# A change to a kernel

A Trainium2 kernel in raw Bass. Each change is traced through the code before it is run; then its result is given, and at the end why.

## The inputs

From the reference program:

~~~python
kernel_name = 'mk_flamingo_gated_d2_seqx_r8_65da0b'
~~~

The reference program's inputs, by name, type and shape:

~~~text
x: float32 [32, 64, 256]
ctx_2048: float32 [32, 64, 256]
mask_Bx2048x2048_ff0: float32 [32, 256, 256]
mask_BxS2_bk0: bool [32, 64]
g_xattn: float32 [2]
g_ffn: float32 [2]
L0_xattn_Wq: float32 [64, 64]
L0_xattn_bq: float32 [64]
L0_xattn_Wk: float32 [64, 64]
L0_xattn_bk: float32 [64]
L0_xattn_Wv: float32 [64, 64]
L0_xattn_bv: float32 [64]
L0_ffn_router_w: float32 [8, 256]
L0_ffn_gate_w: float32 [8, 512, 256]
L0_ffn_up_w: float32 [8, 512, 256]
L0_ffn_down_w: float32 [8, 256, 512]
L1_ffn_gate_up_proj: float32 [4, 256, 512]
L1_ffn_down_proj: float32 [4, 256, 256]
~~~

## The kernel

This version passes the check below. Parts that the changes do not touch are left out, as marked.

~~~python
import math
from contextlib import ExitStack
import concourse.bass as bass
from concourse import mybir
F32 = mybir.dt.float32
BF16 = mybir.dt.bfloat16
F16 = mybir.dt.float16
U8 = mybir.dt.uint8
ALU = mybir.AluOpType
ACT = mybir.ActivationFunctionType
AX = mybir.AxisListType
B, S, D = 32, 64, 256
P = 128
NPAIR = B * S // P
H, DH = 8, 8
NE, NI = 8, 512
# ... lines 17 to 19 left out
KT = D // P
IB = NI // P
IB1 = NI1 // P
UNITS = 2 * NE
# ... lines 24 to 29 stand in the diff
LATE_START = 4 * ROUNDS + 3
CUT_STEP = {TAIL_STEP + 1: {0: 0, 1: 1, 2: 2, 3: 3}}
W_SCALE = 64.0
X_SCALE = 256.0
# ... lines 34 to 36 left out
class Steps:
    def __init__(self, eng, sem):
        self.eng, self.sem, self.n = eng, sem, 0
    def link(self, instruction):
        self.n += 1
        instruction.then_inc(self.sem, 1)
        self.eng.wait_ge(self.sem, self.n)
def build(nc, A, out):
    ctx = ExitStack()
    def sb(name, shape, dt):
        return ctx.enter_context(nc.sbuf_tensor(name, shape, dt))
    def sem(name):
        return ctx.enter_context(nc.semaphore(name))
    x_d = A["x"].rearrange("(p b) s d -> (b s) p d", b=2)
    ctx_d = A["ctx_2048"].rearrange("(p b) s d -> p (b s) d", b=2)
    mask_d = A["mask_Bx2048x2048_ff0"].rearrange("b (t n) m -> b n t m", t=2)
    part_d = nc.dram_tensor("part_scratch", (2, 2, 3, P, D), BF16, kind="Internal").ap()
    with ctx:
        ident = sb("ident", [P, P], F32)
        minus_half = sb("minus_half", [P, NPAIR], F32)
        gates = sb("gates", [P, 4], F32)
        gate_in = sb("gate_in", [P, 4], F32)
        x_res = sb("x_res", [P, NPAIR, D], F32)
# ... lines 60 to 70 left out
        tokw = sb("tokw", [P, NPAIR * NE], F32)
        psG = ctx.enter_context(nc.psum_tensor("psG", [P, 512], F32))
        psU = ctx.enter_context(nc.psum_tensor("psU", [P, 512], F32))
        psY = ctx.enter_context(nc.psum_tensor("psY", [P, 2, 512], F32))
        ps1 = ctx.enter_context(nc.psum_tensor("ps1", [P, 2, 256], F32))
        psT = ctx.enter_context(nc.psum_tensor("psT", [P, 512], F32))
        psV = ctx.enter_context(nc.psum_tensor("psV", [P, 512], F32))
# ... lines 78 to 84 stand in the diff
            qk_split v_split scores_done max_done bias_done exp_done p_turned0 p_turned1 p_turned2 p_turned3 stack1_loaded phi_done plo_done pv_done
            pv_evac on_ready onT_ready xn2_ready xn2T_ready xt_hi xt_split router_done
            logits_done route_exp w_ready gate_ready up_ready tanh_done
            gate_used up_used h_hi h_split down_done dve_step pool_step
# ... lines 89 to 93 left out
        w_gu = sb("w_gu", [P, 2, NE, 2, KT, NI], F16)
        w_dn = sb("w_dn", [P, 2, NE, IB, D], F16)
        w_rt = sb("w_rt", [P, KT, 2 * NE], F16)
        xT = sb("xT", [P, 2, 2, KT, FT], F16)
        early = ExitStack()
        def eb(name, shape, dt):
            return early.enter_context(nc.sbuf_tensor(name, shape, dt))
# ... lines 101 to 103 left out
        bias_v = eb("bias_v", [P, P], F32)
        tri = eb("tri", [P, NE, NE], F32)
        ctx_in = eb("ctx_in", [P, 2, D], F32)
        qk32 = eb("qk32", [P, 2, D], F32)
        rem = eb("rem", [P, 2, D], F32)
        parts = eb("parts", [P, 2, 3, D], BF16)
# ... lines 110 to 112 left out
        q_stack = eb("q_stack", [P, 2, 2, 2, 4, D], BF16)
        k_stack = eb("k_stack", [P, 2, 2, 4, D], BF16)
# ... lines 115 to 131 left out
        bias_row = p_flat[:, 3 * P:4 * P].rearrange("p (w n) -> p w n", w=2)
        bias_turn = p_flat[:, 4 * P:6 * P].rearrange("p (w n) -> p w n", w=2)
        stage_w = p32[:, :, :, :].rearrange("p a b n -> p (a b n)")[:, 0:3 * P].rearrange("p (w c) -> p w c", w=3)
        stage = [stage_t[:, m, :] for m in range(3)]
        rt_in = on[0:NE, :, :].rearrange("p t c -> p (t c)")
        early.close()
        late = ExitStack()
        def lb(name, shape, dt):
            return late.enter_context(nc.sbuf_tensor(name, shape, dt))
# ... lines 141 to 151 left out
        x3T = lb("x3T", [P, 2, KT, P], F32)
# ... lines 153 to 161 left out
        x4T = lb("x4T", [P, 2, KT, NE1, 64], F16)
# ... lines 163 to 165 left out
        d_hp = lb("d_hp", [P, 2, TILE], F16)
        d_yT = d_st[:, 1, 0:4 * P].rearrange("p (h t) -> p h t", h=2)
        late.close()
# ... lines 169 to 180 stand in the diff
        def expert_after(u):
            return u // 2 if u is not None and u % 2 else None
        def tail_pair(n):
# ... lines 184 to 188 left out
            return s[f"p_turned{g % 4}"], 16 * (g // 4 + 1)
        def low_done(g):
            return s["plo_done"], g + 1
# ... lines 192 to 222 stand in the diff
                else:
                    src = A["L0_ffn_down_w"][e].rearrange("(t p) i -> p t i", p=P)
                    dst = stage[m].rearrange("p (t i) -> p t i", t=2)
                sp.dma_start(dst, src).then_inc(s[f"stage{m}_loaded"], 16)
            def load_mask(b, slot):
                sp.dma_start(mask_in[:, slot, :, :], mask_d[b]).then_inc(s[f"mask{slot}_loaded"], 16)
            def store_parts(par, q):
# ... lines 230 to 258 stand in the diff
                sp.dma_start(d_st[:, e % 2, 0:1024].rearrange("p (t i) -> p t i", t=KT),
                             A["L1_ffn_gate_up_proj"][e].rearrange("(t p) i -> p t i", p=P)
                             ).then_inc(s[f"d{e % 2}_loaded"], 16)
                sp.dma_start(d_st[:, e % 2, 1024:1536].rearrange("p (t h) -> p t h", t=IB1),
                             A["L1_ffn_down_proj"][e].rearrange("(t p) h -> p t h", p=P)
                             ).then_inc(s[f"d{e % 2}_loaded"], 16)
            def load_late_ctx(j):
                if j >= 2:
                    sp.wait_ge(s["read_done"], j - 1)
                sp.dma_start(ctx2[:, j % 2, :, :], A["ctx_2048"].rearrange("(j u b) s d -> j (b s) u d", u=2, b=2)[j]
                             ).then_inc(s[f"cx{j % 2}_loaded"], 16)
            def open_late():
                sp.wait_ge(s["w_ready"], NPAIR)
                sp.wait_ge(s["parts_stored"], 16 * NPAIR)
                for slot in range(2):
                    sp.wait_ge(s[f"stack{slot}_loaded"], STACK_DMAS * 16 * (NPAIR // 2))
                    sp.wait_ge(s[f"ctx{slot}_loaded"], 16 * (NPAIR // 2))
                    sp.wait_ge(s[f"mask{slot}_loaded"], 16 * (B // 2))
# ... lines 277 to 289 left out
            def step(n):
                q, par = n // 2, n // 2 % 2
                ja, jb = late_at(n)
                even = n % 2 == 0
                for i in range(8):
# ... lines 295 to 300 left out
                    if even and i == 3 and 1 <= q and q + 1 < NPAIR:
                        sp.wait_ge(s[f"stack{1 - par}_loaded"], STACK_DMAS * 16 * ((q + 1) // 2))
                        store_parts(1 - par, q + 1)
                    if even and i == 2 and q + 3 < NPAIR:
                        sp.wait_ge(s["v_projected"], q + 2)
# ... lines 306 to 316 stand in the diff
                    for e in range(3):
                        load_late_weights(e)
                if n == TAIL_STEP + 1:
                    load_late_weights(3)
                if ja is not None and ja + 1 < ROUNDS:
                    load_late_ctx(ja + 1)
                if jb is not None:
# ... lines 324 to 340 stand in the diff
        @block.gpsimd
        def _(pool):
            st = Steps(pool, s["pool_step"])
            def cut_qk(q, piece):
                remain = rem[:, :, :]
                if piece == 0:
                    pool.wait_ge(s["qk_copied"], 2 * q + 2)
                    pool.wait_ge(s["parts_stored"], 16 * q)
                    st.link(pool.tensor_copy(parts[:, :, 0, :], qk32[:, :, :]))
                elif piece == 1:
                    st.link(pool.tensor_tensor(remain, qk32[:, :, :], parts[:, :, 0, :], ALU.subtract))
                elif piece == 2:
                    st.link(pool.tensor_copy(parts[:, :, 1, :], remain))
                else:
                    pool.tensor_tensor(parts[:, :, 2, :], remain, parts[:, :, 1, :], ALU.subtract
                                       ).then_inc(s["qk_split"], 1)
            def cut_v(q, piece):
# ... lines 358 to 360 left out
                if piece == 0:
                    pool.wait_ge(s["v_copied"], q + 1)
                    st.link(pool.tensor_copy(dst[0], v))
                elif piece == 1:
                    st.link(pool.tensor_tensor(remain, v, dst[0], ALU.subtract))
                elif piece == 2:
                    st.link(pool.tensor_copy(dst[1], remain))
                else:
                    pool.tensor_tensor(dst[2], remain, dst[1], ALU.subtract).then_inc(s["v_split"], 1)
            pool.memset(ident[:, :], 0.0).then_inc(s["zeroed"], 1)
# ... lines 371 to 373 left out
            pool.affine_select(out=ident[:, :], in_=ident[:, :], compare_op=ALU.not_equal, fill=1.0,
                               base=0, pattern=[[-1, P]], channel_multiplier=1).then_inc(s["consts_ready"], 1)
            pool.wait_ge(s["consts_ready"], 3)
            pool.wait_ge(s["ln01_in"], 1)
# ... lines 378 to 385 stand in the diff
            for piece in range(4):
                cut_qk(1, piece)
            pool.memset(tri[:, :, :], 1.0).then_inc(s["consts_ready"], 1)
            pool.memset(bd[:, :], 0.0).then_inc(s["bd_ready"], 1)
            pool.wait_ge(s["consts_ready"], 4)
            pool.affine_select(out=tri[:, :, :], in_=tri[:, :, :], compare_op=ALU.is_gt, fill=0.0,
                               base=0, pattern=[[1, NE], [-1, NE]], channel_multiplier=0).then_inc(s["consts_ready"], 1)
# ... lines 393 to 407 left out
            def p_low(g):
# ... lines 409 to 411 left out
                pool.tensor_tensor(p_parts[:, g % 4, 1, :, :], p32[:, g % 2, :, :], p_parts[:, g % 4, 0, :, :],
                                   ALU.subtract).then_inc(s["plo_done"], 1)
# ... lines 414 to 416 left out
            def late_low(j):
                pool.wait_ge(s["d_hi"], j + 1)
                pool.tensor_tensor(d_hp[:, 1, :], d_h, d_hp[:, 0, :], ALU.subtract).then_inc(s["d_split"], 1)
            def step(n):
                q, tail = n // 2, tail_pair(n)
                ja, jb = late_at(n)
                for i in range(8):
                    g, hp, half = 8 * n + i, i // 2, i % 2
# ... lines 425 to 437 left out
                    else:
                        u1 = unit_at(n, hp, 1)
                        if u1 is not None:
                            h_low(u1)
                    if (n % 2, i) == (1, 7) and q + 2 < NPAIR:
                        cut_qk(q + 2, 0)
                    if n % 2 == 0 and n and i < 3 and q + 1 < NPAIR:
                        cut_qk(q + 1, i + 1)
                    if n % 2 == 0 and i >= 5 and q + 1 < NPAIR:
                        cut_v(q + 1, i - 5)
                    if (n % 2, i) == (1, 0) and q + 1 < NPAIR:
                        cut_v(q + 1, 3)
            for n in steps:
# ... lines 451 to 465 stand in the diff
                    if w < 2:
                        src = src.rearrange("p (h i) -> p h i", h=4)
                        dst = w_bd[rows, w, :].rearrange("p (i b h) -> p b h i", b=2, h=4)[:, b2]
                    else:
                        dst = w_bd[rows, w, S * b2:S * b2 + S]
                    act.activation(dst, src, ACT.Copy).then_inc(s["bias_ready"], 1)
            def w_high(e, m, k):
                act.wait_ge(s["wgrp_T"], 6 * e + 2 * m + k + 1)
                act.activation(weight_part(e, m, k, 0), (psG, psU)[k][:, :], ACT.Copy, scale=W_SCALE
                               ).then_inc(s["w_hi"], 1)
            def copy_qk(n):
                act.wait_ge(s["qk_projected"], n + 1)
                act.wait_ge(s["qk_split"], n)
                act.activation(qk32[:, 0, :], psM[:, 0:D], ACT.Identity, scale=DH ** -0.5,
                               bias=bias_qs[:, 0:1]).then_inc(s["qk_copied"], 1)
                act.activation(qk32[:, 1, :], psM[:, D:2 * D], ACT.Identity,
                               bias=bias_qk[:, 1:2]).then_inc(s["qk_copied"], 1)
# ... lines 483 to 494 left out
            def x_high(q):
                tile = q // 2
                act.wait_ge(s["xn2T_ready"], q + 1)
                if tile >= 2:
                    act.wait_ge(s["up_ready"], UNITS * (tile - 1))
                at = q % 2 * P
                act.activation(xT[:, tile % 2, 0, :, at:at + P], psM[:, 0:2 * P].rearrange("p (k t) -> p k t", k=KT),
# ... lines 502 to 506 left out
            def unit_tanh(u):
                act.wait_ge(s["gate_ready"], u + 1)
                act.activation(th, psG[:, :], ACT.Tanh, scale=0.5 * G_UNSCALE).then_inc(s["tanh_done"], 1)
            def unit_high(u):
                act.wait_ge(s["up_used"], u + 1)
                if u >= 2:
                    act.wait_ge(s["down_done"], 2 * (u - 1))
                act.activation(hp_hi[:, u % 2, :], hb32[:, u % 2, :], ACT.Copy).then_inc(s["h_hi"], 1)
# ... lines 515 to 520 stand in the diff
            def late_exps(j):
                act.wait_ge(s["sc_masked"], j + 1)
                for u in range(2):
                    act.activation(pc[:, u, :], sc[:, u, :], ACT.Exp, bias=cmax[:, u:u + 1],
                                   accum_out=csum[:, u:u + 1]).then_inc(s["c_exp"], 1)
            def late_tanh(j):
                act.wait_ge(s["d_gate"], j + 1)
                act.activation(d_th, ps1[:, :, :].rearrange("p a b -> p (a b)"), ACT.Tanh,
                               scale=0.5 * G_UNSCALE).then_inc(s["d_tanh"], 1)
            def late_x_high(j):
                act.wait_ge(s["xn4T"], j + 1)
                for u in range(2):
                    act.activation(x4T[:, 0, :, :, 32 * u:32 * u + 32],
                                   psV[:, u * D:u * D + D].rearrange("p (k q e) -> p k e q", k=KT, e=NE1),
# ... lines 535 to 540 left out
            def step(n):
                q, tail = n // 2, tail_pair(n)
                ja, jb = late_at(n)
                for i in range(8):
# ... lines 545 to 552 stand in the diff
                        u0 = unit_at(n, hp, 0)
                        if u0 is not None:
                            unit_tanh(u0)
# ... lines 556 to 563 left out
                    else:
                        u1 = unit_at(n, hp, 1)
# ... lines 566 to 583 left out
        @block.tensor
        def _(pe):
            def mm(out_, lhsT, rhs, start=True, stop=True, shares_bank=False):
# ... lines 587 to 608 stand in the diff
                        src = stage[m].rearrange("p (t h) -> p t h", t=IB)[:, i, k * P:k * P + P]
                    else:
                        src = stage[2].rearrange("p (t i) -> p t i", t=2)[
                            :, i % 2, (2 * k + i // 2) * P:(2 * k + i // 2) * P + P]
                    last = pe.transpose(bank[:, i * P:i * P + P], src, ident[:, :])
                last.then_inc(s["wgrp_T"], 1)
            def project_qk(par, q):
                pe.wait_ge(s["xn_ready"], q + 1)
                pe.wait_ge(s[f"ctx{par}_loaded"], 16 * (q // 2 + 1))
                mm(psM[:, 0:D], w_bd[:, 0, :], xn[:, :])
                mm(psM[:, D:2 * D], w_bd[:, 1, :], ctx_in[:, par, :]).then_inc(s["qk_projected"], 1)
            def project_v(par, q):
                for t in range(2):
                    last = mm(psM[:, t * P:t * P + P], ctx_in[:, par, t * P:t * P + P], w_bd[:, 2, :])
                last.then_inc(s["v_projected"], 1)
            def scores(g):
                n, i = g // H, g % H
                par, b2, hp, hh = n // 2 % 2, n % 2, i // 2, i % 2
                if (n % 2, i) == (0, 0):
                    pe.wait_ge(s[f"stack{par}_loaded"], STACK_DMAS * 16 * (n // 4 + 1))
                if g >= 2:
                    pe.wait_ge(s["exp_done"], 2 * (g - 1))
                for nt in range(2):
                    last = mm(score_bank(g)[:, nt, :], q_stack[:, par, hh, b2, hp, nt * P:nt * P + P],
                              k_stack[:, par, b2, hp, :])
                last.then_inc(s["scores_done"], 1)
            def times_v(g):
                n, h = g // H, g % H
                par, b2 = n // 2 % 2, n % 2
# ... lines 638 to 642 left out
                for nt in range(2):
                    dst = psV[:, (nt * H + h) * VC:(nt * H + h + 1) * VC]
                    for i, (part, mt) in enumerate(((0, 0), (0, 1), (1, 0), (1, 1))):
                        last = mm(dst, p_turn[:, g % 4, part, nt, mt, :], v_parts[:, par, mt, b2 * H + h, :],
                                  start=(i == 0), stop=(i == 3))
                last.then_inc(s["pv_done"], 1)
            def turn_attention(pair):
                pe.wait_ge(s["on_ready"], 2 * pair + 2)
                for nt in range(2):
                    last = pe.transpose(square(nt), on[:, nt, :], ident[:, :])
                last.then_inc(s["onT_ready"], 1)
            def turn_xn2(pair):
                pe.wait_ge(s["xn2_ready"], pair + 1)
                for k in range(KT):
                    last = pe.transpose(square(k), xn[:, k * P:k * P + P], ident[:, :])
                last.then_inc(s["xn2T_ready"], 1)
            def router(q):
                at, tp = slice(q % 2 * P, q % 2 * P + P), q // 2 % 2
                pe.wait_ge(s["xt_split"], q + 1)
                for k in range(KT):
                    mm(psM[:, 0:2 * NE], xT[:, tp, 0, k, at], w_rt[:, k, :], start=(k == 0), stop=False)
                for k in range(KT):
                    last = mm(psM[:, 0:NE], xT[:, tp, 1, k, at], w_rt[:, k, 0:NE], start=False, stop=(k == KT - 1))
                last.then_inc(s["router_done"], 1)
            def unit_in(u, bank, which, done):
                tile, e, ip = u // UNITS, u % UNITS // 2, u % 2
                for ib in range(2):
                    i0 = (2 * ip + ib) * P
                    j = 0
                    for kt in range(KT):
                        for wp, xp in ((0, 0), (1, 0), (0, 1)):
                            last = mm(bank[:, ib * FT:ib * FT + FT], w_gu[:, wp, e, which, kt, i0:i0 + P],
# ... lines 675 to 696 stand in the diff
                e = eg % NE
                if t == 0:
                    pe.wait_ge(s["h_split"], u + 1)
                    if ip == 0 and eg >= 2:
                        pe.wait_ge(s["y_used"], 2 * (eg - 1))
                for ib in range(2):
                    at = ib * FT + t * P
                    for i, (hpart, wp) in enumerate(((hp_hi, 0), (hp_hi, 1), (hp_lo, 0))):
                        last = mm(psY[:, eg % 2, t * D:t * D + D], hpart[:, u % 2, at:at + P], w_dn[:, wp, e, 2 * ip + ib, :],
                                  start=(ip == 0 and ib == 0 and i == 0 and t == 0), stop=(ip == 1 and ib == 1 and i == 2),
                                  shares_bank=True)
                last.then_inc(s["down_done"], 1)
            pe.wait_ge(s["bias_ready"], 6)
            project_qk(0, 0)
            pe.wait_ge(s["qk_copied"], 2)
# ... lines 712 to 717 stand in the diff
                        at = (u * KT + k) * P
                        last = pe.transpose(psV[:, at:at + P], src[:, u, k * P:k * P + P], ident[:, :])
                last.then_inc(s[done], 1)
            def late_block_in(j, bank, which, done):
                for ib in range(IB1):
                    for e in range(NE1):
# ... lines 724 to 726 left out
                        for kt in range(KT):
                            for wp, xp in ((0, 0), (1, 0), (0, 1)):
                                last = mm(dst, d_gu[:, wp, e, kt, i0:i0 + P], x4T[:, xp, kt, e, :],
                                          start=(n == 0), stop=(n == 5))
                                n += 1
                last.then_inc(s[done], 1)
            def late_down(j):
                pe.wait_ge(s["d_split"], j + 1)
                pe.wait_ge(s["d_mul"], j + 1)
                for hb in range(2):
                    for e in range(NE1):
                        n = 0
                        for ib in range(IB1):
                            at = (ib * NE1 + e) * 64
                            for wp, hpart in ((0, 0), (1, 0), (0, 1)):
                                last = mm(ps1[:, hb, e * 64:e * 64 + 64], d_dn[:, wp, e, ib, hb * P:hb * P + P],
                                          d_hp[:, hpart, at:at + 64], start=(n == 0), stop=(n == 5))
                                n += 1
                last.then_inc(s["d_down"], 1)
            def late_scores(j):
                pe.wait_ge(s["xt3_done"], j + 1)
                for u in range(2):
                    for k in range(KT):
                        last = mm(psV[:, u * P:u * P + P], x3T[:, u, k, :], ctxT[:, u, k, :], start=(k == 0), stop=(k == 1))
                last.then_inc(s["sc_done"], 1)
            def late_place(ja, jb, hp, place):
                at = (hp, place)
                if ja is not None:
                    if at == (0, 0):
                        if ja:
                            pe.wait_ge(s["xn4_split"], 4 * ja)
                        pe.wait_ge(s[f"cx{ja % 2}_loaded"], 16 * (ja // 2 + 1))
# ... lines 759 to 765 left out
                    elif at == (2, 1):
                        pe.wait_ge(s["c_exp"], 2 * ja + 2)
                        for u in range(2):
                            last = pe.transpose(psV[:, u * P:u * P + P], pc[:, u, :], ident[:, :])
                        last.then_inc(s["pT_ready"], 1)
                    elif at == (3, 0):
                        pe.wait_ge(s["pT_done"], ja + 1)
                        for u in range(2):
                            last = mm(psV[:, u * D:u * D + D], pT[:, u, :], ctx2[:, ja % 2, u, :])
                        last.then_inc(s["read_done"], 1)
# ... lines 776 to 779 left out
                if jb is not None:
# ... lines 781 to 793 left out
                    elif at == (3, 1):
                        pe.wait_ge(s["d_yevac"], jb + 1)
                        for u in range(2):
                            for hb in range(2):
                                at2 = (u * 2 + hb) * P
                                last = pe.transpose(psT[:, at2:at2 + P], d_yT[:, hb, u * P:u * P + P], ident[:, :])
                        last.then_inc(s["d_yT"], 1)
# ... lines 801 to 818 stand in the diff
                        scores(g + 1)
                    if 4 <= g <= 8 * B + 3:
                        times_v(g - 4)
                    if (n % 2, i) == (0, 0) and q + 1 < NPAIR:
                        pe.wait_ge(s["qk_copied"], 2 * (q + 2))
# ... lines 824 to 850 left out
        def _(dve):
            st = Steps(dve, s["dve_step"])
            dve.sem_inc(s["w_split"], 2)
            dve.memset(q_stack[:, 0, :, :, :, :], 0.0).then_inc(s["q_zeroed"], 1)
            st.link(dve.memset(low_max[:, :, :], LOG_P_SCALE))
            def norm1_stats(first, last):
                for p in range(first, last):
                    st.link(dve.bn_stats(stats[:, :], x_res[:, p, :]))
                    st.link(dve.bn_aggr(mean_var[:, p, :], stats[:, :]))
            def norm1_var(first, last, done):
                dve.tensor_scalar(rstd[:, first:last], mean_var[:, first:last, 1], EPS, None, ALU.add).then_inc(done, 1)
            dve.wait_ge(s["x01_loaded"], 16)
# ... lines 863 to 865 left out
            dve.tensor_scalar(bias_qs[:, :], psV[:, 0:1], DH ** -0.5, None, ALU.mult).then_inc(s["bias_set"], 1)
            dve.tensor_copy(bias_qk[:, :], psV[:, 0:2]).then_inc(s["bias_set"], 1)
            def norm1(q):
# ... lines 869 to 873 left out
                dve.tensor_scalar(xn[:, :], x_res[:, q, :], mean_var[:, q, 0:1], rstd[:, q:q + 1],
                                  ALU.subtract, ALU.mult).then_inc(s["xn_ready"], 1)
            def bias_to_v(q):
                dve.wait_ge(s["v_projected"], q + 1)
                dve.wait_ge(s["qk_split"], q + 1)
# ... lines 879 to 882 left out
            def maxima(g):
                n, i = g // H, g % H
                if i == 0:
                    dve.wait_ge(s[f"mask{n % 2}_loaded"], 16 * (n // 2 + 1))
# ... lines 887 to 895 left out
            def w_low(e, m, k):
                dve.wait_ge(s["w_hi"], 6 * e + 2 * m + k + 1)
                dve.scalar_tensor_tensor(out=weight_part(e, m, k, 1), in0=(psG, psU)[k][:, :], scalar=W_SCALE,
                                         in1=weight_part(e, m, k, 0), op0=ALU.mult, op1=ALU.subtract
                                         ).then_inc(s["w_split"], 1)
# ... lines 901 to 921 left out
            def norm2(pair):
                dve.wait_ge(s["pow_done"], pair + 2)
                dve.wait_ge(s["qk_projected"], min(pair + 3, NPAIR))
                dve.tensor_scalar(xn[:, :], x_res[:, pair, :], mv2[:, 0:1], rstd2[:, 0:1],
                                  ALU.subtract, ALU.mult).then_inc(s["xn2_ready"], 1)
            def x_low(q):
                dve.wait_ge(s["xt_hi"], q + 1)
                at, tp = q % 2 * P, q // 2 % 2
                dve.scalar_tensor_tensor(out=xT[:, tp, 1, :, at:at + P],
                                         in0=psM[:, 0:2 * P].rearrange("p (k t) -> p k t", k=KT), scalar=X_SCALE,
                                         in1=xT[:, tp, 0, :, at:at + P], op0=ALU.mult,
                                         op1=ALU.subtract).then_inc(s["xt_split"], 1)
# ... lines 934 to 957 left out
            def gate_mul(u):
                dve.wait_ge(s["tanh_done"], u + 1)
                if u:
                    dve.wait_ge(s["up_used"], u)
                dve.scalar_tensor_tensor(out=ga, in0=th, scalar=1.0, in1=psG[:, :], op0=ALU.add,
                                         op1=ALU.mult).then_inc(s["gate_used"], 1)
            def up_mul(u):
                dve.wait_ge(s["up_ready"], u + 1)
                dve.wait_ge(s["gate_used"], u + 1)
                if u >= 2:
                    dve.wait_ge(s["h_split"], u - 1)
                dve.scalar_tensor_tensor(out=hb32[:, u % 2, :], in0=psU[:, :], scalar=0.5 * G_UNSCALE * G_UNSCALE,
                                         in1=ga, op0=ALU.mult, op1=ALU.mult).then_inc(s["up_used"], 1)
            def add_expert(eg, t):
                tile, e = eg // NE, eg % NE
# ... lines 973 to 975 left out
                if e:
                    dve.wait_ge(s["y_used"], 2 * eg - 1 + t)
                dve.scalar_tensor_tensor(out=x_res[:, row, :], in0=psY[:, eg % 2, t * D:t * D + D],
# ... lines 979 to 991 stand in the diff
                st.link(dve.scalar_tensor_tensor(out=w_rt[:, k, NE:2 * NE], in0=psY[:, 0, k * NE:k * NE + NE],
                                                 scalar=W_SCALE, in1=w_rt[:, k, 0:NE], op0=ALU.mult,
                                                 op1=ALU.subtract))
            def late_cut(e):
                dve.wait_ge(s[f"d{e % 2}_loaded"], 32 * (e // 2 + 1))
                g_in = d_st[:, e % 2, 0:1024].rearrange("p (t i) -> p t i", t=KT)
                d_in = d_st[:, e % 2, 1024:1536].rearrange("p (t i) -> p t i", t=IB1)
                for src, dst in ((g_in, d_gu), (d_in, d_dn)):
                    st.link(dve.tensor_scalar(dst[:, 0, e, :, :], src, W_SCALE, None, ALU.mult))
                    dve.scalar_tensor_tensor(out=dst[:, 1, e, :, :], in0=src, scalar=W_SCALE, in1=dst[:, 0, e, :, :],
                                             op0=ALU.mult, op1=ALU.subtract).then_inc(s["dw_split"], 2)
            def late_stats(j):
                dve.wait_ge(s["y_used"], 2 * NE * (j + 1))
                for u in range(2):
                    st.link(dve.bn_stats(cstat[:, u, :], x_res[:, 2 * j + u, :]))
                for u in range(2):
                    st.link(dve.bn_aggr(cmv[:, u, :], cstat[:, u, :]))
                dve.tensor_scalar(cve[:, :], cmv[:, :, 1], EPS, None, ALU.add).then_inc(s["ln_in"], 1)
            def late_norm(j, i):
# ... lines 1011 to 1015 left out
                for u in range(2):
                    dve.tensor_scalar(xn3[:, u, :], x_res[:, 2 * j + u, :], cmv[:, u, 0:1], crs[:, u:u + 1],
                                      ALU.subtract, ALU.mult).then_inc(s["xn3_ready"], 1)
# ... lines 1019 to 1040 left out
            def late_x_low(j):
                dve.wait_ge(s["xn4_hi"], 2 * j + 2)
                for u in range(2):
                    for k in range(KT):
                        at = (u * KT + k) * P
                        dve.scalar_tensor_tensor(out=x4T[:, 1, k, :, 32 * u:32 * u + 32],
                                                 in0=psV[:, at:at + P].rearrange("p (q e) -> p e q", e=NE1),
                                                 scalar=X_SCALE, in1=x4T[:, 0, k, :, 32 * u:32 * u + 32],
                                                 op0=ALU.mult, op1=ALU.subtract).then_inc(s["xn4_split"], 1)
# ... lines 1050 to 1057 left out
            def late_out(j):
# ... lines 1059 to 1061 left out
                dve.tensor_tensor(xo[:, :, :], psT[:, :].rearrange("p (u h) -> p u h", u=2), x_res[:, 2 * j:2 * j + 2, :],
                                  ALU.add).then_inc(s["d_out"], 1)
            def step(n):
                q, tail = n // 2, tail_pair(n)
                ja, jb = late_at(n)
                for i in range(8):
                    g, hp, half = 8 * n + i, i // 2, i % 2
# ... lines 1069 to 1076 stand in the diff
                            dve.wait_ge(s["mask_m_loaded"], 16)
                            st.link(dve.tensor_scalar(dy_gate[:, :], gates[:, 3:4], 1.0 / W_SCALE, None, ALU.mult))
                        if e is not None:
# ... lines 1080 to 1089 left out
                    if half == 0:
                        u1 = unit_at(n, hp, 1)
                        if u1 is not None:
                            up_mul(u1)
                    else:
                        u0 = unit_at(n, hp, 0)
                        if u0 is not None:
# ... lines 1097 to 1104 stand in the diff
                        bias_to_v(q + 1)
                    if tail is not None and (n % 2, i) == (0, 6):
                        attention_to_x(tail)
# ... lines 1108 to 1119 left out
                    if half == 1:
# ... lines 1121 to 1150 left out
~~~

## The check

Each version is built for the chip and then run in the instruction-level simulator with its race detector on. The run must end, and the outputs must be finite and agree with the reference within bounds. A version can fail by a data race, a semaphore race, a deadlock, NaN or inf, wrong values, a read of memory that it has not written, or a refusal by the build. The simulator fills memory that was never written with NaN and refuses most reads of bytes that still belong to an earlier tile. The race detector takes semaphore waits and drains, with what follows from them, as order. Queue order serves between TensorE's matmuls and transposes, except in the row-tile case below; on another engine it does not order a compute instruction's write after an earlier compute instruction's read, whatever the distance. It also counts as data races, when nothing orders them, two engines on one PSUM bank and 32-partition quadrant, reads included; two matmuls from different row tiles of one tiling mode into one bank and quadrant; and two Pool instructions in which different Q7 cores both read or both write the same 16 partitions, the cores being counted from each operand's start partition. A wait on an engine's compute instruction covers its earlier compute instructions. Most reads of SBUF or PSUM bytes last written under another tensor's name are refused, padding included.

## Change 1, to the kernel above

~~~diff
--- before.py
+++ after.py
@@ -24,6 +24,8 @@
 N_UNITS = ROUNDS * UNITS
 FT = 4 * S
 FIRST = 5
+W_PIECES = 6 * NE
+W_AHEAD = 8
 TAIL_STEP = B + 1
 VC = 3 * DH + 1
 EPS = 1e-5
@@ -78,7 +80,7 @@
         psM = ctx.enter_context(nc.psum_tensor("psM", [P, 512], F32))
         bd = sb("bd", [P, P], F32)
         names = """x01_loaded ln01_in pow01_done stacks_set q_zeroed bias_set bias_turned biasT_ready x_loaded
-            small_loaded stage0_loaded stage1_loaded stage2_loaded ctx0_loaded ctx1_loaded
+            wst_loaded wv_loaded brow_loaded bias_v_loaded gate_loaded rt_loaded stage0_loaded stage1_loaded stage2_loaded ctx0_loaded ctx1_loaded
             mask0_loaded mask1_loaded parts_stored stack0_loaded out_stored consts_ready zeroed gates_ready
             v_copied x1_done lg_done y_used x3_done d_upT wst_T router_T wgrp_T
             w_split bias_ready ln_in pow_done xn_ready qk_projected v_projected qk_copied w_hi
@@ -169,12 +171,14 @@
         block = ctx.enter_context(nc.Block())
         w_in = [A["L0_xattn_Wq"], A["L0_xattn_Wk"], A["L0_xattn_Wv"]]
         b_in = [A["L0_xattn_bq"], A["L0_xattn_bk"]]
-        N_SMALL = 3 + 2 + 1 + 1 + 2
         STACK_DMAS = 2 * 6
         def weight_part(e, m, k, part):
             if m < 2:
                 return w_gu[:, part, e, m, k, :]
             return w_dn[:, part, e, 2 * k:2 * k + 2, :].rearrange("p t h -> p (t h)")
+        def weight_at(g):
+            w = W_AHEAD + g
+            return (w // 6, w % 6 // 2, w % 2) if w < W_PIECES else None
         def unit_at(n, hp, lag):
             u = 4 * (n - FIRST) + hp - 1 - lag
             return u if 0 <= u < N_UNITS else None
@@ -192,31 +196,39 @@
         def late_at(n):
             j = n - LATE_START
             return (j if 0 <= j < ROUNDS else None), (j - 1 if 0 < j <= ROUNDS else None)
+        def load_stacks(eng, par, q, piece):
+            eng.wait_ge(s["parts_stored"], 16 * (q + 1))
+            if q < 2:
+                eng.wait_ge(s["stacks_set"], 2)
+                eng.wait_ge(s["q_zeroed"], q + 1)
+            hh, i = piece // 2, piece % 2
+            lo = 64 * hh
+            src = [[part_d[par, w, c].rearrange("(g d r) n -> g d (r n)", g=2, d=DH)[hh]
+                    for c in range(3)] for w in range(2)]
+            eng.dma_start(
+                q_stack[lo + 24 * i:lo + 24 * i + 24, par, hh, :, :, :].rearrange("r b h n -> r (b h n)"),
+                src[0][i].unsqueeze(1).broadcast_to([DH, 3, 2048])
+            ).then_inc(s[f"stack{par}_loaded"], 16)
+            eng.dma_start(
+                k_stack[lo + 24 * i:lo + 24 * i + 24, par, :, :, :].rearrange("r b h n -> r (b h n)"),
+                part_d[par, 1].rearrange("c (g d r) n -> g d c (r n)", g=2, d=DH)[hh]
+            ).then_inc(s[f"stack{par}_loaded"], 16)
+            if i == 0:
+                eng.dma_start(q_stack[lo + 48:lo + 56, par, hh, :, :, :].rearrange("r b h n -> r (b h n)"),
+                             src[0][2]).then_inc(s[f"stack{par}_loaded"], 16)
+            else:
+                eng.dma_start(k_stack[lo + 48:lo + 56, par, :, :, :].rearrange("r b h n -> r (b h n)"),
+                             src[1][0]).then_inc(s[f"stack{par}_loaded"], 16)
         steps = range(LATE_START + ROUNDS + 1)
         @block.sync
         def _(sp):
-            sp.dma_start(x_res[:, 0:2, :], x_d[:, 0:2, :]).then_inc(s["x01_loaded"], 16)
-            for w in range(3):
+            def load_small_weight(w, done):
                 sp.dma_start(stage_w[0:S, w, :].rearrange("o (b c) -> o b c", b=2),
-                             w_in[w].unsqueeze(1).broadcast_to([S, 2, S])).then_inc(s["small_loaded"], 16)
-            for w in range(2):
-                sp.dma_start(bias_row[:, w, :], b_in[w].rearrange("(a n) -> a n", a=1)
-                             ).then_inc(s["small_loaded"], 16)
-            sp.dma_start(bias_v[:, :].rearrange("p (b n) -> p b n", b=2),
-                         A["L0_xattn_bv"].rearrange("(a b n) -> a b n", a=1, b=1).broadcast_to([P, 2, S])
-                         ).then_inc(s["small_loaded"], 16)
-            sp.dma_start(rt_in, A["L0_ffn_router_w"]).then_inc(s["small_loaded"], 16)
-            for n, g in ((0, "g_xattn"), (2, "g_ffn")):
-                sp.dma_start(gate_in[:, n:n + 2],
-                             A[g].rearrange("(a n) -> a n", a=1).broadcast_to([P, 2])
-                             ).then_inc(s["small_loaded"], 16)
-            sp.dma_start(ctx_in[:, 0, :], ctx_d[0]).then_inc(s["ctx0_loaded"], 16)
-            sp.dma_start(ctx_in[:, 1, :], ctx_d[1]).then_inc(s["ctx1_loaded"], 16)
-            def load_weight_stage(e, m):
-                if e == NE:
-                    return
+                             w_in[w].unsqueeze(1).broadcast_to([S, 2, S])).then_inc(s[done], 16)
+            def load_weight_stage(c):
+                e, m = c // 3, c % 3
                 if e:
-                    sp.wait_ge(s["wgrp_T"], 6 * (e - 1) + 2 * (m + 1))
+                    sp.wait_ge(s["wgrp_T"], 2 * (c - 3) + 2)
                 if m < 2:
                     src = A[("L0_ffn_gate_w", "L0_ffn_up_w")[m]][e].rearrange("(t p) h -> p t h", p=P)
                     dst = stage[m].rearrange("p (t h) -> p t h", t=IB)
@@ -230,29 +242,6 @@
                 sp.wait_ge(s["qk_split"], q + 1)
                 sp.dma_start(part_d[par].rearrange("w c r n -> r w c n"),
                              parts[:, :, :, :]).then_inc(s["parts_stored"], 16)
-            def load_stacks(par, q, piece):
-                sp.wait_ge(s["parts_stored"], 16 * (q + 1))
-                if q < 2:
-                    sp.wait_ge(s["stacks_set"], 2)
-                    sp.wait_ge(s["q_zeroed"], q + 1)
-                hh, i = piece // 2, piece % 2
-                lo = 64 * hh
-                src = [[part_d[par, w, c].rearrange("(g d r) n -> g d (r n)", g=2, d=DH)[hh]
-                        for c in range(3)] for w in range(2)]
-                sp.dma_start(
-                    q_stack[lo + 24 * i:lo + 24 * i + 24, par, hh, :, :, :].rearrange("r b h n -> r (b h n)"),
-                    src[0][i].unsqueeze(1).broadcast_to([DH, 3, 2048])
-                ).then_inc(s[f"stack{par}_loaded"], 16)
-                sp.dma_start(
-                    k_stack[lo + 24 * i:lo + 24 * i + 24, par, :, :, :].rearrange("r b h n -> r (b h n)"),
-                    part_d[par, 1].rearrange("c (g d r) n -> g d c (r n)", g=2, d=DH)[hh]
-                ).then_inc(s[f"stack{par}_loaded"], 16)
-                if i == 0:
-                    sp.dma_start(q_stack[lo + 48:lo + 56, par, hh, :, :, :].rearrange("r b h n -> r (b h n)"),
-                                 src[0][2]).then_inc(s[f"stack{par}_loaded"], 16)
-                else:
-                    sp.dma_start(k_stack[lo + 48:lo + 56, par, :, :, :].rearrange("r b h n -> r (b h n)"),
-                                 src[1][0]).then_inc(s[f"stack{par}_loaded"], 16)
             def load_late_weights(e):
                 if e >= 2:
                     sp.wait_ge(s["dw_split"], 4 * (e - 1))
@@ -306,11 +295,11 @@
                         sp.dma_start(ctx_in[:, 1 - par, :], ctx_d[q + 3]).then_inc(s[f"ctx{1 - par}_loaded"], 16)
                     if even and i >= 6 and q + 1 < NPAIR:
                         sp.wait_ge(s["scores_done"], 8 * n)
-                        load_stacks(1 - par, q + 1, i - 6)
+                        load_stacks(sp, 1 - par, q + 1, i - 6)
                     if not even and i < 2 and q + 1 < NPAIR:
-                        load_stacks(1 - par, q + 1, i + 2)
-                    if n < NE and i in (2, 4, 6):
-                        load_weight_stage(n + 1, i // 2 - 1)
+                        load_stacks(sp, 1 - par, q + 1, i + 2)
+                    if i % 2 == 0 and 6 + g // 2 < 3 * NE:
+                        load_weight_stage(6 + g // 2)
                 if n == TAIL_STEP:
                     open_late()
                     load_late_ctx(0)
@@ -324,17 +313,25 @@
                     sp.wait_ge(s["d_out"], jb + 1)
                     sp.dma_start(out.rearrange("(j u b) s d -> j (b s) u d", u=2, b=2)[jb], xo[:, :, :]
                                  ).then_inc(s["out_stored"], 16)
+            load_small_weight(0, "wst_loaded")
+            load_small_weight(1, "wst_loaded")
+            sp.dma_start(x_res[:, 0:2, :], x_d[:, 0:2, :]).then_inc(s["x01_loaded"], 16)
+            sp.dma_start(ctx_in[:, 0, :], ctx_d[0]).then_inc(s["ctx0_loaded"], 16)
+            load_small_weight(2, "wv_loaded")
             load_mask(0, 0)
+            for c in range(3):
+                load_weight_stage(c)
+            sp.dma_start(ctx_in[:, 1, :], ctx_d[1]).then_inc(s["ctx1_loaded"], 16)
             load_mask(1, 1)
+            store_parts(0, 0)
+            for piece in range(2):
+                load_stacks(sp, 0, 0, piece)
             sp.dma_start(x_res[:, 2:16, :], x_d[:, 2:16, :]).then_inc(s["x_loaded"], 16)
-            store_parts(0, 0)
-            for piece in range(4):
-                load_stacks(0, 0, piece)
             store_parts(1, 1)
+            for c in range(3, 6):
+                load_weight_stage(c)
             sp.wait_ge(s["v_projected"], 1)
             sp.dma_start(ctx_in[:, 0, :], ctx_d[2]).then_inc(s["ctx0_loaded"], 16)
-            for m in range(3):
-                load_weight_stage(0, m)
             for n in steps:
                 step(n)
             sp.wait_ge(s["out_stored"], 16 * ROUNDS)
@@ -378,8 +375,6 @@
             pool.tensor_tensor(rstd[:, 0:2], rstd[:, 0:2], minus_half[:, 0:2], ALU.pow).then_inc(s["pow01_done"], 1)
             pool.memset(k_stack[:, :, :, :, :], 1.0).then_inc(s["stacks_set"], 1)
             pool.memset(v_parts[:, :, :, :, :], 1.0).then_inc(s["stacks_set"], 1)
-            for piece in range(4):
-                cut_qk(0, piece)
             pool.wait_ge(s["stacks_set"], 2)
             for piece in range(4):
                 cut_v(0, piece)
@@ -451,15 +446,25 @@
                 step(n)
         @block.scalar
         def _(act):
-            act.wait_ge(s["small_loaded"], 16 * N_SMALL)
-            act.activation(gates[:, :], gate_in[:, :], ACT.Tanh).then_inc(s["gates_ready"], 1)
+            for w in range(2):
+                act.dma_start(bias_row[:, w, :], b_in[w].rearrange("(a n) -> a n", a=1)
+                              ).then_inc(s["brow_loaded"], 16)
+            act.dma_start(bias_v[:, :].rearrange("p (b n) -> p b n", b=2),
+                          A["L0_xattn_bv"].rearrange("(a b n) -> a b n", a=1, b=1).broadcast_to([P, 2, S])
+                          ).then_inc(s["bias_v_loaded"], 16)
+            act.dma_start(rt_in, A["L0_ffn_router_w"]).then_inc(s["rt_loaded"], 16)
+            for n, g in ((0, "g_xattn"), (2, "g_ffn")):
+                act.dma_start(gate_in[:, n:n + 2],
+                              A[g].rearrange("(a n) -> a n", a=1).broadcast_to([P, 2])
+                              ).then_inc(s["gate_loaded"], 16)
+            act.wait_ge(s["brow_loaded"], 32)
             for w in range(2):
                 act.activation(bias_turn[:, w, :].rearrange("p (i b h) -> p b h i", b=2, h=4),
                                bias_row[:, w, :].rearrange("p (b h i) -> p b h i", b=1, h=4).broadcast_to([1, 2, 4, 16]),
                                ACT.Copy).then_inc(s["bias_turned"], 1)
-            act.wait_ge(s["wst_T"], 3)
             act.wait_ge(s["consts_ready"], 3)
             for w in range(3):
+                act.wait_ge(s["wst_T"], w + 1)
                 for b2 in range(2):
                     rows = slice(S * b2, S * b2 + S)
                     src = psM[rows, w * S:w * S + S]
@@ -515,6 +520,14 @@
             act.wait_ge(s["bias_set"], 2)
             copy_qk(0)
             copy_qk(1)
+            act.wait_ge(s["gate_loaded"], 32)
+            act.activation(gates[:, :], gate_in[:, :], ACT.Tanh).then_inc(s["gates_ready"], 1)
+            for w in range(W_AHEAD // 2):
+                w_high(w // 6, w % 6 // 2, w % 2)
+            for piece in range(2, 4):
+                load_stacks(act, 0, 0, piece)
+            for w in range(W_AHEAD // 2, W_AHEAD):
+                w_high(w // 6, w % 6 // 2, w % 2)
             def late_copy(sem_in, j, dst, ps, sem_out):
                 act.wait_ge(s[sem_in], j + 1)
                 act.activation(dst, ps, ACT.Copy).then_inc(s[sem_out], 1)
@@ -545,8 +558,9 @@
                     g, hp, half = 8 * n + i, i // 2, i % 2
                     if 1 <= g <= 8 * B:
                         p_high(g - 1)
-                    if n < NE and hp < 3:
-                        w_high(n, hp, half)
+                    w = weight_at(g)
+                    if w is not None:
+                        w_high(*w)
                     if g < 8 * B:
                         exps(g)
                     if half == 0:
@@ -587,22 +601,17 @@
                 return pe.matmul(out_, lhsT, rhs, start=start, stop=stop, skip_group_check=shares_bank)
             def square(sl):
                 return psM[:, sl * P:sl * P + P]
-            pe.wait_ge(s["small_loaded"], 16 * N_SMALL)
             pe.wait_ge(s["consts_ready"], 3)
             for w in range(3):
+                if w != 1:
+                    pe.wait_ge(*((s["wst_loaded"], 32) if w == 0 else (s["wv_loaded"], 16)))
                 pe.transpose(psM[:, w * S:w * S + S], stage_w[0:S, w, :], ident[0:S, 0:S]).then_inc(s["wst_T"], 1)
             pe.wait_ge(s["bias_turned"], 2)
             for w in range(2):
                 pe.transpose(psV[:, w:w + 1], bias_turn[:, w, :], ident[0:1, 0:1]).then_inc(s["biasT_ready"], 1)
-            for k in range(KT):
-                last = pe.transpose(psY[:, 0, k * NE:k * NE + NE], rt_in[:, k * P:k * P + P], ident[0:NE, 0:NE])
-            last.then_inc(s["router_T"], 1)
             def weight_transposes(e, m, k):
                 pe.wait_ge(s[f"stage{m}_loaded"], 16 * e + 16)
                 pe.wait_ge(s["w_split"], 6 * e + 2 * m + k + 1)
-                u = unit_at(e, m, 0)
-                if u:
-                    pe.wait_ge(s[("gate_used", "up_used")[k]], u)
                 bank = (psG, psU)[k]
                 for i in range(4):
                     if m < 2:
@@ -675,22 +684,18 @@
                                       xT[:, tile % 2, xp, kt, :], start=(j == 0), stop=(j == 5))
                             j += 1
                 last.then_inc(done, 1)
-            def unit_gate(u, copies):
+            def unit_gate(u):
                 tile, e, ip = u // UNITS, u % UNITS // 2, u % 2
                 if u:
                     pe.wait_ge(s["gate_used"], u)
                 if u % UNITS == 0:
                     pe.wait_ge(s["xt_split"], 2 * tile + 2)
-                if tile == 0:
-                    pe.wait_ge(s["w_split"], 2 + copies)
-                    if ip == 0:
-                        pe.wait_ge(s["w_split"], 2 + 6 * (e + 1))
+                if u == 0:
+                    pe.wait_ge(s["w_split"], 2 + W_PIECES)
                 unit_in(u, psG, 0, s["gate_ready"])
-            def unit_up(u, copies):
+            def unit_up(u):
                 if u:
                     pe.wait_ge(s["up_used"], u)
-                if u < UNITS:
-                    pe.wait_ge(s["w_split"], 2 + copies)
                 unit_in(u, psU, 1, s["up_ready"])
             def unit_down(u, t):
                 eg, ip = u // 2, u % 2
@@ -712,6 +717,12 @@
             project_v(0, 0)
             pe.wait_ge(s["v_copied"], 1)
             project_qk(1, 1)
+            for w in range(W_AHEAD):
+                weight_transposes(w // 6, w % 6 // 2, w % 2)
+            pe.wait_ge(s["rt_loaded"], 16)
+            for k in range(KT):
+                last = pe.transpose(psY[:, 0, k * NE:k * NE + NE], rt_in[:, k * P:k * P + P], ident[0:NE, 0:NE])
+            last.then_inc(s["router_T"], 1)
             def late_turn(src, done):
                 for u in range(2):
                     for k in range(KT):
@@ -801,18 +812,17 @@
             def step(n):
                 q, tail = n // 2, tail_pair(n)
                 ja, jb = late_at(n)
-                copies = 6 * min(n, NE)
                 for i in range(8):
                     g, hp, half = 8 * n + i, i // 2, i % 2
-                    if n < NE and hp < 3:
-                        weight_transposes(n, hp, half)
-                        copies += 1
+                    w = weight_at(g)
+                    if w is not None:
+                        weight_transposes(*w)
                     u0, u2 = unit_at(n, hp, 0), unit_at(n, hp, 2)
                     if u0 is not None:
                         if half == 0:
-                            unit_gate(u0, copies)
+                            unit_gate(u0)
                         else:
-                            unit_up(u0, copies)
+                            unit_up(u0)
                     if u2 is not None:
                         unit_down(u2, half)
                     if g + 1 < 8 * B:
@@ -979,13 +989,19 @@
                                          scalar=tokw[:, row * NE + e:row * NE + e + 1], in1=x_res[:, row, :],
                                          op0=ALU.mult, op1=ALU.add).then_inc(s["y_used"], 1)
             norm1(0)
-            dve.wait_ge(s["small_loaded"], 16 * N_SMALL)
+            dve.wait_ge(s["qk_copied"], 2)
+            st.link(dve.tensor_copy(parts[:, :, 0, :], qk32[:, :, :]))
+            st.link(dve.tensor_tensor(rem[:, :, :], qk32[:, :, :], parts[:, :, 0, :], ALU.subtract))
+            st.link(dve.tensor_copy(parts[:, :, 1, :], rem[:, :, :]))
+            dve.tensor_tensor(parts[:, :, 2, :], rem[:, :, :], parts[:, :, 1, :], ALU.subtract).then_inc(s["qk_split"], 1)
+            dve.wait_ge(s["bias_v_loaded"], 16)
             bias_to_v(0)
             norm1(1)
             dve.memset(q_stack[:, 1, :, :, :, :], 0.0).then_inc(s["q_zeroed"], 1)
-            dve.wait_ge(s["x_loaded"], 16)
-            norm1_stats(2, 4)
+            for w in range(W_AHEAD):
+                w_low(w // 6, w % 6 // 2, w % 2)
             dve.wait_ge(s["consts_ready"], 5)
+            dve.wait_ge(s["gates_ready"], 1)
             dve.wait_ge(s["router_T"], 1)
             for k in range(KT):
                 st.link(dve.tensor_scalar(w_rt[:, k, 0:NE], psY[:, 0, k * NE:k * NE + NE], W_SCALE, None, ALU.mult))
@@ -1069,8 +1085,9 @@
                     done = expert_after(unit_at(n, hp, 3))
                     if g < 8 * B:
                         maxima(g)
-                    if n < NE and hp < 3:
-                        w_low(n, hp, half)
+                    w = weight_at(g)
+                    if w is not None:
+                        w_low(*w)
                     if half == 0:
                         e = CUT_STEP.get(n, {}).get(hp)
                         if e == 0:
@@ -1097,8 +1114,10 @@
                             gate_mul(u0)
                     if done is not None:
                         add_expert(done, half)
-                    if n == 0 and i < 6:
-                        norm1_stats(4 + 2 * i, 6 + 2 * i)
+                    if (n, i) == (0, 0):
+                        dve.wait_ge(s["x_loaded"], 16)
+                    if n == 0 and i < 7:
+                        norm1_stats(2 + 2 * i, 4 + 2 * i)
                     if (n, i) == (0, 6):
                         norm1_var(2, NPAIR, s["ln_in"])
                     if (n % 2, i) == (0, 4) and q + 1 < NPAIR:
~~~

### Trace

1. The diff in order.
- Constants: `W_PIECES = 48`, `W_AHEAD = 8`.
- `small_loaded` becomes `wst_loaded`, `wv_loaded`, `brow_loaded`, `bias_v_loaded`, `gate_loaded`, `rt_loaded`. `N_SMALL` goes.
- `weight_at(g)` maps g to piece 8+g. `load_stacks` takes an engine.
- SP: small weights first, `load_weight_stage(c)` over c = 0..23, a new prologue order, pieces 0 and 1 of the first stack.
- Pool: `cut_qk(0, ·)` goes.
- ACT: issues the bias, router and gate DMAs. The wait `wst_T` 3 becomes `w + 1` inside the loop. Gate tanh moves later. `w_high` of 0..7 and stack pieces 2 and 3 are added.
- PE: split waits for the `psM` transposes, router transposes moved, eight weight transposes ahead, `copies` waits and the `gate_used`/`up_used` wait dropped.
- DVE: cuts q = 0 itself, eight `w_low` ahead, `x_loaded` wait and `norm1_stats` moved into step 0.

2. Pieces and coverage. In the prologue w = 0..7. In steps g = 0 gives w = 8, g = 39 gives w = 47, g = 40 gives None. All 48 pieces are cut by n = 4. Does dropping the `gate_used` wait let a transpose overwrite a unit's `psG`? `unit_at(n, hp, 0)` is 4(n−5)+hp−1, first non-negative at n = 5, hp = 1. No unit runs before the last piece, and `unit_gate(0)` waits `w_split` 50, which is the two seeds plus 48. Closed by `if u == 0`.

3. Weight staging. `load_weight_stage(3)` has e = 1 and waits `wgrp_T` 2(0)+2 = 2, the two transposes of piece group 0, which read stage 0. c = 5 waits 6. In steps, c = 6 + g//2, so g = 0 gives c = 6 waiting 8, met by the prologue's eight transposes; g = 34 gives c = 23 waiting 42, that is w = 0..41. At g = 34 the PE reaches w = 42, which needs stage 0 for e = 7, c = 21, issued at g = 30. No cycle there. Pieces w = 6 and 7 need `stage0_loaded` 32 from c = 3, which SP issues after `store_parts(1, 1)`.

4. Could the prologue deadlock? SP's `store_parts(0, 0)` waits `qk_split` 1, from DVE after `qk_copied` 2, from ACT `copy_qk(0)`. ACT `copy_qk(1)` waits `qk_projected` 2, for which PE needs `v_copied` 1, from DVE's `bias_to_v(0)` after its own cut. `store_parts(1, 1)` waits Pool's cut of q = 1, which needs `qk_copied` 4 and `parts_stored` 16. ACT's pieces 2 and 3 wait `parts_stored` 16, `stacks_set` 2, `q_zeroed` 1, none of which depends on ACT's later `w_high`. The chain moves forward.

5. Do ACT and SP DMAs on `stack0_loaded` make an ambiguous wait? Two engines issue 6 DMAs each, 12 in all, and PE waits 12·16 = 192, the full total. `parts_stored` 16 on ACT: the second store is issued only after SP itself has seen 16 in `load_stacks`, so no partial fill from it can meet the wait. Likewise `brow_loaded` 32, `gate_loaded` 32 and `wst_loaded` 32 each wait for the full sum of their two DMAs. No semaphore race here.

6. `qk_split` is now raised by DVE first, then Pool. Pool's increment follows `qk_copied` 4, and ACT's `copy_qk(1)` waited `qk_split` 1 first, so the order is fixed. `parts` and `rem` by DVE are linked instruction by instruction through `st.link`. Pool's `cut_v(0)` waits `v_copied` 1, after `bias_to_v` has waited `qk_split` 1. Even if its left-out `remain` is `rem`, it is ordered.

7. Now ACT's bias loop and `psM`. `psM` is `[P, 512]` F32, 2 KiB per partition, one bank. PE runs, for w = 0, 1, 2, `pe.transpose(psM[:, w * S:w * S + S], ...)`, each writing all 128 partitions, so all four quadrants. PE's only waits inside this loop are `wst_loaded` 32 at w = 0 and `wv_loaded` 16 at w = 2. ACT's first pass is `act.wait_ge(s["wst_T"], 1)`, then it reads `src = psM[rows, 0:64]` for rows 0:64 and 64:128. Is the transpose at w = 1, columns 64:128, ordered against that read? The increment to 1 comes from w = 0 only, and w = 1 follows with no wait on ACT.

8. Could another wait order the two? ACT's waits before the read are `brow_loaded` 32, `consts_ready` 3 and `wst_T` 1; none follows the w = 1 transpose. PE waits for ACT only at `pe.wait_ge(s["bias_turned"], 2)`, after all three transposes, and `bias_ready` 6 later still. ACT's second pass waits `wst_T` 2 and again leaves w = 2 free: it hangs on a DMA, `wv_loaded`, unrelated to ACT. The columns are disjoint, but the Trainium skill's PSUM page says a TensorE write and a ScalarE read on the same bank and quadrant collide even at disjoint columns. The old single wait `wst_T` 3 had closed exactly this; the new `w + 1` reopens it. The suspicion stands.

9. The remaining places. Router: `rt_in` lies in `on`, read by PE after `rt_loaded` 16, and DVE waits `router_T` before `w_rt`. `gates` is waited through the added `gates_ready` 1 on DVE. `norm1_stats` runs i = 0..6 over pairs 2..15, with `x_loaded` at (0, 0), ahead of `norm1_var` at (0, 6). `w_high` and `w_low` on `psG`/`psU` are chained by `wgrp_T`, `w_hi` and `w_split`, so each bank goes to one engine at a time. These close.

10. Weighing. The only fault found is the `psM` bank: ACT reads the w = 0 columns while PE may write w = 1, and reads w = 1 while PE may write w = 2. No wait orders either pair on any schedule, and it lies near the start of the run, before any value could go wrong. The forecast is a data race, as a PSUM bank conflict between TensorE and ScalarE.

Verdict before the run: it fails with a data race (chance of passing: 5 in 100).

### Result

The version failed with a data race.

~~~text
PsumBankConflict: PSUM bank conflict (core 0): Activation READ(psM) and the earlier PE WRITE(psM) both use PSUM bank 7, partitions 0-31, and nothing orders them: the earlier instruction is PE instruction #2 and engine Activation is only synchronized with PE instructions through #1.
Prior Instruction I-5834 :  PE Matmult out=[dt.float32@psM_set+64:[[512, 128], [1, 64]]] in=[dt.float32@ident_set:[[128, 64], [1, 64]], dt.float32@p32_set+128:[[1024, 64], [1, 128]]] start_tensor_calc=True stop_tensor_calc=True is_transpose=True tile_size=(64, 128) tile_position=(0, 0)  update:S[wst_T]++1
Current Instruction I-3002 : ACT Activation wait:S[wst_T]>=1 out=[dt.float32@w_bd_set:[[384, 64], [1, 4], [8, 16]]] in=[dt.float32@psM_set:[[512, 64], [1, 64]], 0, 1, 0] func=ActivationFunctionType.Copy  update:S[bias_ready]++1
~~~

## Trying a fix

Steps 7 and 8 found this fault. PE instruction #2 is the `w = 1` transpose into `psM`; Activation is synchronized only through #1 by `wst_T` >= 1. The repair puts all three transposes before ACT's first `psM` read: ACT waits for `wst_T` 3.

~~~diff
--- before.py
+++ after.py
@@ -463,7 +463,7 @@
                                bias_row[:, w, :].rearrange("p (b h i) -> p b h i", b=1, h=4).broadcast_to([1, 2, 4, 16]),
                                ACT.Copy).then_inc(s["bias_turned"], 1)
+            act.wait_ge(s["wst_T"], 3)
             act.wait_ge(s["consts_ready"], 3)
             for w in range(3):
-                act.wait_ge(s["wst_T"], w + 1)
                 for b2 in range(2):
                     rows = slice(S * b2, S * b2 + S)
~~~

With `wst_T` 3 every transpose into `psM` ends before ACT reads the bank, and PE's next `psM` write waits for `bias_ready` 6. The third transpose needs only `wv_loaded` 16, whose DMA SP issues with no wait ahead of it, and `consts_ready`, so no cycle arises. The split loads and the pieces cut ahead stay. The remaining risk is a second fault hidden by this early one, perhaps through an alias in a left-out line. Chance of passing: 85 in 100.

The patched version passed the check.

The run confirms that ACT's wait for all three transposes clears the bank conflict and that no second fault follows in the simulator; the patched version was not run on a chip. It cures the fault, giving up the split `w + 1` wait: ACT's copies for w = 0 and 1 again wait for `wv_loaded`. Another repair, not run, would have PE wait on `bias_ready` between the transposes. The forecast's "needs only `wv_loaded` 16" omits `wst_loaded` 32, earlier in PE's queue.

## Why change 1 failed

The rule is stated by the check and by the Trainium skill's PSUM page: TensorE writing and ScalarE reading one bank and quadrant at once collide, even at disjoint columns. Before the change, `act.wait_ge(s["wst_T"], 3)` ahead of the loop protected the reads. A run on a chip could go wrong: overlapping accesses raise `PSUM_COLLISION`, and the reads mostly return wrong data. Whether these two overlap in time on a chip was not measured.

The trace in hindsight. Step 7 decided it: the increment to 1 "comes from w = 0 only, and w = 1 follows with no wait on ACT". Step 8's recount of ACT's earlier waits holds: `brow_loaded` 32, `consts_ready` 3 and `wst_T` 1. Step 4 says `v_copied` 1 comes from DVE's `bias_to_v(0)`, but the printed part of that function shows only its waits; the increment is left out. The result settles the first pair; the second pair in step 10, `psM` at w = 1 against the w = 2 write, rests on the code alone. The patched version bears out the closed doubts of steps 3 to 6 in the simulator, since it keeps those lines.

To carry over. When one wait for several TensorE transposes is split into a wait for each, check whether the transposes share a PSUM bank and quadrant: unless another wait orders them, a reader released after the first can meet the later writes even at other columns.
